# A change to a kernel

A Trainium2 kernel in raw Bass. Each change is traced through the code before it is run; then its result is given, and at the end why.

## The inputs

From the reference program:

~~~python
kernel_name = 'mk_decoder_preln_d2_seqx_r8_70d41b'
~~~

The reference program's inputs, by name, type and shape:

~~~text
x: float32 [64, 128, 128]
ctx_1024: float32 [64, 77, 128]
mask_BxS2_ik0: int32 [64, 77]
L0_attn_w_qkv: float32 [384, 128]
L0_attn_b_qkv: float32 [384]
L0_attn_w_out: float32 [128, 128]
L0_attn_b_out: float32 [128]
L0_xattn_ln_g: float32 [128]
L0_xattn_ln_b: float32 [128]
L0_xattn_Wq: float32 [128, 1024]
L0_xattn_Wkv: float32 [128, 2048]
L0_xattn_Wm: float32 [128, 1024]
L0_xattn_Wo: float32 [1024, 128]
L0_xattn_bo: float32 [128]
L0_ffn_router_w: float32 [8, 128]
L0_ffn_w1: float32 [8, 128, 512]
L0_ffn_b1: float32 [8, 512]
L0_ffn_w2: float32 [8, 512, 128]
L0_ffn_b2: float32 [8, 128]
L1_attn_W1: float32 [128, 512]
L1_attn_b1: float32 [512]
L1_attn_W2: float32 [128, 128]
L1_attn_b2: float32 [128]
L1_attn_gamma: float32 [128]
L1_attn_beta: float32 [128]
L1_xattn_Wq: float32 [128, 128]
L1_xattn_bq: float32 [128]
L1_xattn_Wk: float32 [128, 128]
L1_xattn_bk: float32 [128]
L1_xattn_Wv: float32 [128, 128]
L1_xattn_bv: float32 [128]
L1_xattn_Wo: float32 [128, 128]
L1_xattn_bo: float32 [128]
L1_ffn_w_gate: float32 [352, 128]
L1_ffn_w_up: float32 [352, 128]
L1_ffn_w_down: float32 [128, 352]
~~~

## The kernel

This version passes the check below. Parts that the changes do not touch are left out, as marked.

~~~python
from contextlib import ExitStack
import numpy as np
import concourse.bass as bass
from concourse import mybir
F32 = mybir.dt.float32
BF16 = mybir.dt.bfloat16
I32 = mybir.dt.int32
U32 = mybir.dt.uint32
ALU = mybir.AluOpType
ACT = mybir.ActivationFunctionType
AX = mybir.AxisListType
B, S, D = 64, 128, 128
H, DH = 16, 8
NG, NU = 4, 4
CK = 77
XH, XD = 16, 64
INNER = XH * XD
NP = XH // 2
E, FF = 8, 512
CAP = -(-3 * B * S // (2 * E))
GI = 352
# ... lines 22 to 25 left out
def due(value):
    return not isinstance(value, int) or value > 0
def inside(b):
    return not isinstance(b, int) or 0 <= b < B
class Memory:
# ... lines 31 to 38 left out
    def sbuf(self, name, shape, dt=F32):
        return self.ctx.enter_context(self.nc.sbuf_tensor(f"{self.stage}_{name}", list(shape), dt))
    def psum(self, name, shape, dt=F32):
        return self.ctx.enter_context(self.nc.psum_tensor(f"{self.stage}_{name}", list(shape), dt))
    def sem(self, name):
        self.sems.append(self.nc.alloc_semaphore(f"{self.stage}_{name}"))
        return self.sems[-1]
def over_sequences(eng, step, n=B, head=2, tail=2):
    for b in range(head):
        step(b, b % 2, False)
    with eng.Fori(head // 2, (n - tail) // 2) as j:
        for r in range(2):
# ... lines 51 to 56 stand in the diff
    with eng.Fori(head // 4, (n - tail) // 4) as j:
        for r in range(4):
            step(4 * j + r, r)
    for b in range(n - tail, n):
        step(b, b % 4)
def wait_for_loads(nc, loaded, pairs):
    with nc.Block() as block:
        @block.sync
        def _(sp):
            sp.wait_ge(loaded, 16 * len(pairs))
def bcast(row, parts=128):
    return row.rearrange("(a n) -> a n", a=1).broadcast_to([parts, row.shape[0]])
class NormBuffers:
    def __init__(self, mem, name="ln"):
        self.stats = mem.sbuf(f"{name}_stats", [128, 2, 6])
# ... lines 72 to 75 left out
        self.stats_done = mem.sem(f"{name}_stats_done")
# ... lines 77 to 79 left out
        self.xn_done = mem.sem(f"{name}_xn_done")
def norm_statistics(dve, ln, x, b, p, waited=False):
    if not waited and due(b - 1):
        dve.wait_ge(ln.xn_done, b - 1)
    dve.bn_stats(ln.stats[:, p], x).then_inc(ln.stats_done, 1)
    dve.wait_ge(ln.stats_done, b + 1)
def norm_moments(dve, ln, p):
    dve.bn_aggr(ln.mv[:, p], ln.stats[:, p]).then_inc(ln.moments_done, 1)
def norm_rsqrt(pool, ln, consts, b, p):
# ... lines 89 to 94 left out
def norm_apply(dve, ln, x, b, p):
    dve.wait_ge(ln.rstd_done, b + 1)
    dve.tensor_scalar(ln.xn[:, p], x, ln.mv[:, p, 0:1], ln.rstd[:, p:p + 1], ALU.subtract, ALU.mult)\
        .then_inc(ln.xn_done, 1)
def causal_attention_weights(mem, w):
    wT = mem.sbuf("wT", [128, 5, 128])
    woT = mem.sbuf("woT", [128, 128])
    bias = mem.sbuf("bias", [128, 4])
    bv = mem.sbuf("bv", [128, 128])
    bo = mem.sbuf("bo", [128, 128])
    rope = mem.sbuf("rope", [128, 4, 128])
    mask32 = mem.sbuf("mask32", [128, NG, 128])
    own = mem.sbuf("own", [128, NU])
    loads = [(wT[:], w["a_wT"]), (woT[:], w["a_woT"]), (bias[:], w["a_bias"]),
# ... lines 109 to 111 left out
def stage_causal_attention(nc, X, w, consts, tiles, later, rest, rest_loaded):
    with ExitStack() as ctx:
        mem = Memory(nc, ctx, "a")
        wT, woT, bias, bv, bo, rope, mask32, own = tiles
        mask = mem.sbuf("mask", [128, NG, 128], BF16)
# ... lines 117 to 119 left out
        kx = mem.sbuf("kx", [128, 2, NU, 128])
        vx = mem.sbuf("vx", [128, 2, NU, 128])
        low = mem.sbuf("low", [128, NG, NU])
        sums = mem.sbuf("sums", [128, NG, NU])
        rec = mem.sbuf("rec", [128, NG, NU])
        pr = mem.sbuf("pr", [128, NG, NU, 128])
        pn = mem.sbuf("pn", [128, NG, NU, 128])
        prT = mem.sbuf("prT", [128, 2, NG, NU, 128])
        oT = mem.sbuf("oT", [128, 128])
        sc = mem.psum("sc", [128, NG, 512])
        tr = mem.psum("tr", [128, 2, 512])
        pf = mem.psum("pf", [128, 512])
        pm = mem.psum("pm", [128, 512])
        p_xT, p_v, p_y, po = pf[:, 0:128], pm[:, 0:128], pm[:, 128:256], pm[:, 256:384]
        ready = mem.sem("ready")
        xT_made, xT_copied = mem.sem("xT_made"), mem.sem("xT_copied")
        proj_made, v_made = mem.sem("proj_made"), mem.sem("v_made")
        turned, roped = mem.sem("turned"), mem.sem("roped")
        kx_made, vx_made = mem.sem("kx_made"), mem.sem("vx_made")
        scored, low_found, exped = mem.sem("scored"), mem.sem("low_found"), mem.sem("exped")
        rec_made, pn_made = mem.sem("rec_made"), mem.sem("pn_made")
        tr_made, prT_act, prT_dve = mem.sem("tr_made"), mem.sem("prT_act"), mem.sem("prT_dve")
        pv_made, oT_made = mem.sem("pv_made"), mem.sem("oT_made")
        y_made, y_added, bo_added = mem.sem("y_made"), mem.sem("y_added"), mem.sem("bo_added")
        ln = NormBuffers(mem, "ln")
        with nc.Block() as block:
            @block.sync
            def _(sp):
                for dst, src in rest:
                    sp.dma_start(dst, src).then_inc(rest_loaded, 16)
                for pairs, loaded in later:
                    for dst, src in pairs:
                        sp.dma_start(dst, src).then_inc(loaded, 16)
            @block.tensor
            def _(pe):
                def transpose_x(b, p):
                    pe.wait_ge(ln.xn_done, b + 1)
                    if due(4 * b):
                        pe.wait_ge(turned, 4 * b)
                    pe.transpose(p_xT, ln.xn[:, p], consts.ident[:]).then_inc(xT_made, 1)
                def project_qk(b):
                    pe.wait_ge(xT_copied, b + 1)
                    for n in range(4):
                        last = pe.matmul(pf[:, 128 * n:128 * n + 128], wT[:, n], xT[:], start=True, stop=True)
                    last.then_inc(proj_made, 1)
                def project_v(b):
                    pe.wait_ge(xT_copied, b + 1)
                    if due(b):
                        pe.wait_ge(vx_made, b)
                    if due(b - 1):
                        pe.wait_ge(y_added, b - 1)
                    pe.matmul(p_v, xT[:], wT[:, 4], start=True, stop=True).then_inc(v_made, 1)
                def score(b, p, half):
                    n = 4 * b + 2 * half
                    if due(n - 2):
                        pe.wait_ge(exped, n - 2)
                    pe.wait_ge(roped, b + 1)
                    pe.wait_ge(kx_made, b + 1)
# ... lines 178 to 195 left out
                def values(b, p):
# ... lines 197 to 207 left out
                def project_out(b):
                    pe.wait_ge(oT_made, b + 1)
                    pe.matmul(p_y, oT[:], woT[:], start=True, stop=True).then_inc(y_made, 1)
# ... lines 211 to 239 left out
            def _(dve):
                def statistics(b, p):
                    if due(b - 1):
                        dve.wait_ge(ln.xn_done, b - 1)
                    dve.bn_stats(ln.stats[:, p], X[:, b]).then_inc(ln.stats_done, 1)
# ... lines 245 to 276 left out
                def invert(b, g):
                    n = 4 * b + g
                    if due(n - 3):
                        dve.wait_ge(pn_made, n - 3)
                    dve.wait_ge(exped, n + 1)
                    dve.reciprocal(rec[:, g], sums[:, g]).then_inc(rec_made, 1)
                def copy_probs(b, p, g):
                    if due(b - 1):
                        dve.wait_ge(pv_made, b - 1)
                    dve.wait_ge(tr_made, 4 * b + g + 1)
                    dve.tensor_copy(prT[:, p, g].rearrange("p u k -> p (u k)"), tr[:, g % 2]).then_inc(prT_dve, 1)
                def copy_out(b):
                    if due(b):
                        dve.wait_ge(y_made, b)
                    dve.wait_ge(pv_made, b + 1)
                    dve.tensor_copy(oT[:], po).then_inc(oT_made, 1)
                def residual(b):
                    dve.wait_ge(bo_added, b + 1)
                    dve.wait_ge(y_made, b + 1)
                    dve.tensor_tensor(X[:, b], p_y, X[:, b], ALU.add).then_inc(y_added, 1)
# ... lines 297 to 365 left out
                def copy_probs(b, p, g):
                    if due(b - 1):
                        act.wait_ge(pv_made, b - 1)
                    act.wait_ge(tr_made, 4 * b + g + 1)
                    act.activation(prT[:, p, g], tr[:, g % 2].rearrange("p (u k) -> p u k", u=NU), ACT.Copy)\
                        .then_inc(prT_act, 1)
# ... lines 372 to 384 left out
                def spread_keys(b, p):
                    pool.wait_ge(roped, b + 1)
                    if due(4 * b - 4):
                        pool.wait_ge(scored, 4 * b - 4)
                    pool.tensor_tensor(kx[:, p], qk[:, p, 1].unsqueeze(1).broadcast_to([128, NU, 128]),
                                       own[:].unsqueeze(2).broadcast_to([128, NU, 128]), ALU.mult).then_inc(kx_made, 1)
# ... lines 391 to 397 left out
                def add_bias(b):
                    pool.wait_ge(ln.xn_done, b + 1)
                    pool.tensor_tensor(X[:, b], X[:, b], bo[:], ALU.add).then_inc(bo_added, 1)
# ... lines 401 to 427 left out
    bo = mem.sbuf("bo", [128, 128])
# ... lines 429 to 433 left out
    loads = [(wq[:].rearrange("p a b -> p (a b)"), w["b_wq"]),
            (wk[:].rearrange("p a b -> p (a b)"), wkv[:, 0:INNER]),
            (wv[:].rearrange("p a b -> p (a b)"), wkv[:, INNER:2 * INNER]),
            (wm[:].rearrange("p a b -> p (a b)"), w["b_wm"]),
            (wo[:], w["b_wo"].rearrange("(i p) d -> p i d", p=128)),
            (gain[:], w["b_gain"]), (bo[:], bcast(w["b_bo"])), (rwT[:], w["r_wT"]), (tri[:], w["tri"]),
            (rank[:], bcast(w["rank"])), (base[:], bcast(w["base"]))]
    return (wq, wk, wv, wm, wo, gain, bo, rwT, tri, rank, base), loads
def stage_memory_attention(nc, X, w, consts, tiles):
    KN = S + CK
    NJ = 4
    with ExitStack() as ctx:
        mem = Memory(nc, ctx, "b")
        wq, wk, wv, wm, wo, gain, bo, rwT, tri, rank, base = tiles
# ... lines 448 to 487 left out
        kT = mem.sbuf("kT", [128, 2, NP, KN])
        vt = mem.sbuf("vt", [128, 2, INNER])
        vm = mem.sbuf("vm", [128, 2, INNER])
        low = mem.sbuf("low", [128, 2, 4])
        sums = mem.sbuf("sums", [128, 2, 4])
        rec = mem.sbuf("rec", [128, 2, 4])
        pr = mem.sbuf("pr", [128, 2, 4, 256])
        pn = mem.sbuf("pn", [128, 2, 4, 256])
        prT = mem.sbuf("prT", [128, 2, 2, 2, 2, 128])
        oT = mem.sbuf("oT", [128, 2, NP, 128])
        sc = mem.psum("sc", [128, 2, 2, 512])
        tr = mem.psum("tr", [128, 512])
        pj = mem.psum("pj", [128, 2, 512])
        pm = mem.psum("pm", [128, 512])
        po, p_y = pm[:, 0:256], pm[:, 256:384]
# ... lines 503 to 505 left out
        scored, low_found, exped = mem.sem("scored"), mem.sem("low_found"), mem.sem("exped")
        rec_made, normed = mem.sem("rec_made"), mem.sem("normed")
        tr_made, prT_made = mem.sem("tr_made"), mem.sem("prT_made")
        pv_made, oT_made = mem.sem("pv_made"), mem.sem("oT_made")
        y_made, y_added, bo_added = mem.sem("y_made"), mem.sem("y_added"), mem.sem("bo_added")
        ln = NormBuffers(mem, "ln")
# ... lines 512 to 641 left out
                def project_out(b, p):
                    pe.wait_ge(oT_made, NJ * b + NJ)
                    for i in range(NP):
                        last = pe.matmul(p_y, oT[:, p, i], wo[:, i], start=i == 0, stop=i == NP - 1)
                    last.then_inc(y_made, 1)
# ... lines 647 to 725 left out
                def residual(b):
                    dve.wait_ge(bo_added, b + 1)
                    dve.wait_ge(y_made, b + 1)
                    dve.tensor_tensor(X[:, b], p_y, X[:, b], ALU.add).then_inc(y_added, 1)
# ... lines 730 to 1022 left out
                def add_bias(b):
                    pool.wait_ge(ln.xn_done, b + 1)
                    pool.tensor_tensor(X[:, b], X[:, b], bo[:], ALU.add).then_inc(bo_added, 1)
# ... lines 1026 to 1076 left out
def stage_experts(nc, X, w, consts, tiles):
    T = 4
# ... lines 1079 to 1082 left out
        mem = Memory(nc, ctx, "e")
# ... lines 1084 to 1093 left out
        py = mem.psum("py", [128, 2, 512])
        w_loaded = [mem.sem("w_loaded0"), mem.sem("w_loaded1")]
        x_loaded = [mem.sem("x_loaded0"), mem.sem("x_loaded1")]
        xT_made, xT_copied = mem.sem("xT_made"), mem.sem("xT_copied")
# ... lines 1098 to 1101 left out
        tiles = lambda t: t.rearrange("(g t p) d -> g p t d", t=T, p=128)
# ... lines 1103 to 1200 left out
                def copy_xT(j, k):
                    if due(NF * (N * j + k - 1)):
                        dve.wait_ge(h_made, NF * (N * j + k - 1))
                    dve.wait_ge(xT_made, N * j + k + 1)
                    dve.tensor_copy(xT[:, k % 2], px[:, k % 2]).then_inc(xT_copied, 1)
# ... lines 1206 to 1229 left out
    part = mem.sbuf("part", [128, 3])
    own = mem.sbuf("own", [128, NU])
    loads = [(w1[:].rearrange("p a b -> p (a b)"), w["d_w1"]), (w2[:], w["d_w2"]), (b2[:], bcast(w["d_b2"])),
            (gain[:], w["d_gain"]), (rows[:], w["d_rows"]), (ones[:], w["d_ones"]), (part[:], w["d_part"]),
            (own[:], w["d_own"])]
    return (w1, w2, b2, gain, rows, ones, part, own), loads
def stage_silu_attention(nc, X, w, consts, tiles):
# ... lines 1237 to 1239 left out
    with ExitStack() as ctx:
        mem = Memory(nc, ctx, "d")
        w1, w2, b2, gain, rows, ones, part, own = tiles
        parts = mem.sbuf("parts", [128, 3, 256], BF16)
        rest = mem.sbuf("rest", [128, 256])
        biases = mem.sbuf("biases", [128, 640], BF16)
# ... lines 1246 to 1252 left out
        vx = mem.sbuf("vx", [128, 4, NU, 128])
# ... lines 1254 to 1265 left out
        sc = mem.psum("sc", [128, NG, 512])
        pq = mem.psum("pq", [128, 512])
        po = mem.psum("po", [128, 512])
        px = mem.psum("px", [128, 512])
        pz = mem.psum("pz", [128, 512])
        p_v, p_qku, p_z, p_y = pq[:, 0:128], pq[:, 128:512], pz[:, 0:128], pz[:, 128:256]
# ... lines 1272 to 1277 left out
        eps_added, rstd_done, xn_done = mem.sem("eps_added"), mem.sem("rstd_done"), mem.sem("xn_done")
        xT_made, xT_copied, proj_made = mem.sem("xT_made"), mem.sem("xT_copied"), mem.sem("proj_made")
        qk_acted, vx_made, qx_made = mem.sem("qk_acted"), mem.sem("vx_made"), mem.sem("qx_made")
        scored, at_made, pv_made = mem.sem("scored"), mem.sem("at_made"), mem.sem("pv_made")
        zT_made, y_made = mem.sem("zT_made"), mem.sem("y_made")
        const_added, y_added = mem.sem("const_added"), mem.sem("y_added")
        steps = dict(n=B + 2, head=4, tail=10)
        with nc.Block() as block:
            @block.tensor
            def _(pe):
                def transpose_x(b, p):
                    pe.wait_ge(xn_done, b + 1)
                    if due(b):
                        pe.wait_ge(xT_copied, b)
                    pe.transpose(px[:, 0:128], xn[:, p], consts.ident[:]).then_inc(xT_made, 1)
# ... lines 1293 to 1348 left out
            def _(act):
                def copy_xT(b, p):
                    if due(b - 1):
                        act.wait_ge(proj_made, b - 1)
                    act.wait_ge(xT_made, b + 1)
                    act.activation(xT[:, p], px[:, 0:128], ACT.Copy).then_inc(xT_copied, 1)
# ... lines 1355 to 1360 left out
                def spread_values(b, r):
# ... lines 1362 to 1392 left out
            def _(dve):
# ... lines 1394 to 1400 left out
                def statistics(b, p):
                    dve.bn_stats(x_stats[:, p], X[:, b]).then_inc(x_seen, 1)
# ... lines 1403 to 1411 left out
                def spread_queries(b, r):
                    if due(b - 1):
                        dve.wait_ge(scored, b - 1)
                    dve.wait_ge(qk_acted, b + 1)
                    dve.tensor_tensor(qx[:, r % 2], qku[:, r, 0].unsqueeze(1).broadcast_to([128, NU, 128]),
                                      own[:].unsqueeze(2).broadcast_to([128, NU, 128]), ALU.mult).then_inc(qx_made, 1)
                def gate_z(b, r):
                    if due(b):
                        dve.wait_ge(y_made, b)
                    dve.wait_ge(pv_made, b + 1)
                    dve.scalar_tensor_tensor(out=zT[:], in0=po[:, 0:128], scalar=1.0 / S, in1=qku[:, r, 2],
                                             op0=ALU.mult, op1=ALU.mult).then_inc(zT_made, 1)
                def residual(b, p):
                    dve.wait_ge(const_added, b + 1)
                    dve.wait_ge(rstd_done, b + 7)
                    dve.scalar_tensor_tensor(out=X[:, b], in0=p_y, scalar=rstd[:, p, 1:2], in1=X[:, b],
                                             op0=ALU.mult, op1=ALU.add).then_inc(y_added, 1)
# ... lines 1429 to 1481 left out
                dve.memset(vx[:], 0.0).then_inc(zeroed, 1)
                dve.wait_ge(zeroed, 1)
                for b in range(AHEAD):
                    dve.wait_ge(early_fetched[b], 16)
                    dve.scalar_tensor_tensor(out=X[:, b], in0=early[:, b], scalar=consts.gate[:, b:b + 1],
                                             in1=X[:, b], op0=ALU.mult, op1=ALU.add).then_inc(combined, 1)
                    if b < LEAD:
# ... lines 1489 to 1491 left out
                        statistics(b, b % 2)
# ... lines 1493 to 1498 left out
            def _(pool):
                def add_const(b):
                    pool.wait_ge(xn_done, b + 1)
                    pool.tensor_tensor(X[:, b], X[:, b], const[:], ALU.add).then_inc(const_added, 1)
                def fetch(b, dst, offset, sem):
                    pool.indirect_dma_start(out=dst, out_offset=None, in_=answers,
                                            in_offset=bass.IndirectOffsetOnAxis(ap=offset, axis=0),
                                            bounds_check=E * CAP - 1, oob_is_err=False).then_inc(sem, 16)
                def invert(n, p):
                    pool.wait_ge(moments_done, n + 1)
                    pool.tensor_tensor(var_eps[:, p], mv[:, p, :, 1], consts.eps[:].broadcast_to([128, 2]), ALU.add)\
                        .then_inc(eps_added, 1)
                    pool.wait_ge(eps_added, n + 1)
                    pool.tensor_tensor(rstd[:, p], var_eps[:, p], consts.minus_half[:].broadcast_to([128, 2]), ALU.pow)\
                        .then_inc(rstd_done, 1)
                def step(b, r):
# ... lines 1515 to 1522 left out
                    if inside(b + 4) or inside(b - 2):
                        invert(b + 4, r % 2)
# ... lines 1525 to 1527 left out
                    fetch(b, got[:, b % 4], consts.get_slot[:, b:b + 1], fetched[b % 4])
                for b in range(LEAD):
                    invert(b, b % 2)
                pool.wait_ge(prepared, 10)
                over_fours(pool, step, **steps)
def context_attention_weights(mem, w):
    wT = mem.sbuf("wT", [128, 3, 128])
    woT = mem.sbuf("woT", [128, 128])
# ... lines 1536 to 1552 stand in the diff
        cT = mem.sbuf("cT", [128, 2, CK])
# ... lines 1554 to 1574 stand in the diff
        proj_made, v_made = mem.sem("proj_made"), mem.sem("v_made")
# ... lines 1576 to 1584 stand in the diff
        with nc.Block() as block:
            @block.sync
            def _(sp):
                def step(b, p, last):
                    if due(b - 1):
                        sp.wait_ge(v_made, b - 1)
                    sp.dma_start(cT[:, p], w["ctxT"][b]).then_inc(c_loaded[p], 16)
                over_sequences(sp, step)
            @block.tensor
            def _(pe):
                def transpose_x(b, p):
                    pe.wait_ge(ln.xn_done, b + 1)
                    if due(2 * b):
                        pe.wait_ge(qk_made, 2 * b)
                    pe.transpose(p_xT, ln.xn[:, p], consts.ident[:]).then_inc(xT_made, 1)
                def project_qk(b, p):
                    pe.wait_ge(c_loaded[p], 8 * b + 16 if p == 0 else 8 * b + 8)
                    pe.wait_ge(xT_copied, b + 1)
                    pe.matmul(pf[:, 0:128], wT[:, 0], xT[:], start=True, stop=True)
                    pe.matmul(pf[:, 128:128 + CK], wT[:, 1], cT[:, p], start=True, stop=True).then_inc(proj_made, 1)
# ... lines 1605 to 1786 stand in the diff
                    if due(b):
# ... lines 1788 to 1868 stand in the diff
class Fp4Buffers:
    def __init__(self, mem, name, v, t, power=None):
        n, nb = v.shape[1], t.shape[1]
        self.v, self.t = v, t
        self.on_act = power is None
        self.n = 5 if self.on_act else 6
        self.scale = mem.sbuf(f"{name}_scale", [128, 2, nb])
        self.power = mem.sbuf(f"{name}_power", [128, n])[:] if self.on_act else power
# ... lines 1877 to 1887 left out
def per_block(t):
    return t.unsqueeze(2).broadcast_to([t.shape[0], t.shape[1], QB])
def fp4_step(dve, f, x, b, p, k):
# ... lines 1891 to 1896 left out
    if k == 1:
        if due(b - 1):
            dve.wait_ge(f.q_done, b - 1)
        op = dve.tensor_scalar(f.scale[:, p], f.t, 1.0 / 6.0, 1e-12, ALU.mult, ALU.max)
    if k == 2:
        op = dve.reciprocal(f.t, f.scale[:, p])
    if k == 3:
        if due(b):
            dve.wait_ge(f.sum_done, b)
        op = dve.tensor_tensor(blocks(f.v), blocks(x), per_block(f.t), ALU.mult)
# ... lines 1907 to 1910 left out
    if k == 5:
        if due(b - 1):
            dve.wait_ge(f.round_done, b - 1)
        op = dve.tensor_scalar(f.magic[:, p], f.power, 1.0, FP4_MAGIC, ALU.max, ALU.mult)
    op.then_inc(f.steps, 1)
def fp4_magic(act, f, consts, b, p):
# ... lines 1917 to 1922 left out
    act.activation(f.magic[:, p], f.magic[:, p], ACT.Identity, bias=consts.magic[:, 1:2]).then_inc(f.magic_done, 1)
# ... lines 1924 to 1932 left out
def fp4_round(eng, f, b, p, q_read):
    if due(b):
        eng.wait_ge(f.q_done, b)
    eng.wait_ge(f.sum_done, b + 1)
    eng.tensor_tensor(f.rounded[:], f.sum[:, p], f.magic[:, p], ALU.subtract).then_inc(f.round_done, 1)
    if due(b - 1):
        eng.wait_ge(q_read, b - 1)
    eng.wait_ge(f.round_done, b + 1)
    eng.tensor_tensor(blocks(f.q[:, p]), blocks(f.rounded[:]), per_block(f.scale[:, p]), ALU.mult)\
        .then_inc(f.q_done, 1)
def fp4_weights_raw(mem, w):
    raw = mem.sbuf("raw", [128, 3, 3 * 128])
    loads = [(raw[:, 2, 0:GI], w["g_down"])]
# ... lines 1946 to 1948 left out
def stage_fp4_ffn(nc, X, w, consts, tiles):
    with ExitStack() as ctx:
        mem = Memory(nc, ctx, "g")
        wT = mem.sbuf("wT", [128, 2, GI])
# ... lines 1953 to 1960 left out
        pm, ph = pt[:, 384:512], pt[:, 0:384]
        pg = mem.psum("pg", [128, 512])
        pu = mem.psum("pu", [128, 2, 512])
        py = mem.psum("py", [128, 512])
# ... lines 1965 to 1967 left out
        xT_made, xT_copied = mem.sem("xT_made"), mem.sem("xT_copied")
        gu_made, gated_done, h_done = mem.sem("gu_made"), mem.sem("gated_done"), mem.sem("h_done")
        hT_made, hT_copied = mem.sem("hT_made"), mem.sem("hT_copied")
        y_made, y_added, stored = mem.sem("y_made"), mem.sem("y_added"), mem.sem("stored")
# ... lines 1972 to 1975 left out
        ln = NormBuffers(mem, "ln")
# ... lines 1977 to 1980 left out
        with nc.Block() as block:
            @block.sync
            def _(sp):
                rows = w["out"].rearrange("b t d -> t b d")
                for n in range(B // 8):
                    sp.wait_ge(y_added, 8 * n + 8)
# ... lines 1987 to 2021 left out
                def step(b, p, last):
                    if inside(b + 1):
                        up(b + 1, 1 - p)
                    if inside(b - 1):
                        down(b - 1, 1 - p)
# ... lines 2027 to 2030 left out
            def _(act):
                def normalise(b, p):
# ... lines 2033 to 2035 left out
                    act.activation(ln.xn[:, p], X[:, b], ACT.Identity, bias=shift[:, p:p + 1],
                                   scale=ln.rstd[:, p:p + 1]).then_inc(ln.xn_done, 1)
                def copy_xT(b):
                    if due(b):
                        act.wait_ge(gu_made, b)
                    act.wait_ge(xT_made, b + 1)
                    act.activation(xT[:], pm, ACT.Copy).then_inc(xT_copied, 1)
# ... lines 2043 to 2077 left out
                def residual(b):
                    dve.wait_ge(y_made, b + 1)
                    dve.tensor_tensor(X[:, b], py[:, 0:128], X[:, b], ALU.add).then_inc(y_added, 1)
# ... lines 2081 to 2150 left out
    pf = mem.psum("pf", [128, 512])
    fp4 = Fp4Buffers(mem, "w", pf[:, 0:NW], pf[:, NW:NW + NW // QB])
    pt = mem.psum("pt", [128, 2, 512])
    made, copied = mem.sem("made"), mem.sem("copied")
# ... lines 2155 to 2184 left out
        self.ident = mem.sbuf("ident", [128, 128])
        self.ident_bf = mem.sbuf("ident_bf", [128, 128], BF16)
# ... lines 2187 to 2198 left out
        mem = Memory(nc, ctx, "all")
        w = w | {n: nc.dram_tensor(n, (E * CAP, D), F32, kind="Internal").ap() for n in ("scratch_x", "scratch_y")}
        X = mem.sbuf("X", [128, B, D])
        consts = Consts(mem)
# ... lines 2203 to 2211 left out
        loads, rest = [eighths[0], (consts.ident[:], w["ident"])], eighths[1:]
# ... lines 2213 to 2232 left out
        stage_causal_attention(nc, X, w, consts, first[1], [(pairs, loaded) for _, _, pairs, loaded in later],
                               rest, rest_loaded)
        for stage, tiles, pairs, loaded in later:
# ... lines 2236 to 2243 left out
    head = feature // DH
# ... lines 2245 to 2255 left out
    scale = -1.0 / np.sqrt(DH)
# ... lines 2257 to 2303 left out
~~~

## The check

Each version is built for the chip and then run in the instruction-level simulator with its race detector on. The run must end, and the outputs must be finite and agree with the reference within bounds. A version can fail by a data race, a semaphore race, a deadlock, NaN or inf, wrong values, a read of memory that it has not written, or a refusal by the build. The simulator fills memory that was never written with NaN and refuses most reads of bytes that still belong to an earlier tile. The race detector takes semaphore waits and drains, with what follows from them, as order. Queue order serves between TensorE's matmuls and transposes, except in the row-tile case below; on another engine it does not order a compute instruction's write after an earlier compute instruction's read, whatever the distance. It also counts as data races, when nothing orders them, two engines on one PSUM bank and 32-partition quadrant, reads included; two matmuls from different row tiles of one tiling mode into one bank and quadrant; and two Pool instructions in which different Q7 cores both read or both write the same 16 partitions, the cores being counted from each operand's start partition. A wait on an engine's compute instruction covers its earlier compute instructions. Most reads of SBUF or PSUM bytes last written under another tensor's name are refused, padding included.

## Change 1, to the kernel above

~~~diff
--- before.py
+++ after.py
@@ -51,6 +51,14 @@
             step(2 * j + r, r, False)
     for b in range(n - tail, n):
         step(b, b % 2, b == n - 1)
+def over_sequences_and_ends(eng, step, before, after, head=2, tail=6):
+    for b in range(-before, head):
+        step(b, b % 2)
+    with eng.Fori(head // 2, (B - tail) // 2) as j:
+        for r in range(2):
+            step(2 * j + r, r)
+    for b in range(B - tail, B + after):
+        step(b, b % 2)
 def over_fours(eng, step, n, head, tail):
     for b in range(head):
         step(b, b % 4)
@@ -1536,17 +1544,17 @@
     bias = mem.sbuf("bias", [128, 2])
     bv = mem.sbuf("bv", [128, 128])
     bo = mem.sbuf("bo", [128, 128])
-    hsel = mem.sbuf("hsel", [128, H])
+    own = mem.sbuf("own", [128, NU])
     mask = mem.sbuf("mask", [128, B, CK], I32)
     loads = [(wT[:], w["f_wT"]), (woT[:], w["f_woT"]), (bias[:], w["f_bias"]), (bv[:], bcast(w["f_bv"])),
-            (bo[:], bcast(w["f_bo"])), (hsel[:], w["hsel"]),
+            (bo[:], bcast(w["f_bo"])), (own[:], w["d_own"]),
             (mask[:].rearrange("p b k -> p (b k)"), bcast(w["mask"].rearrange("b k -> (b k)")))]
-    return (wT, woT, bias, bv, bo, hsel, mask), loads
+    return (wT, woT, bias, bv, bo, own, mask), loads
 def stage_context_attention(nc, X, w, consts, tiles):
     KP = 96
     with ExitStack() as ctx:
         mem = Memory(nc, ctx, "f")
-        wT, woT, bias, bv, bo, hsel, mask = tiles
+        wT, woT, bias, bv, bo, own, mask = tiles
         allowed = mem.sbuf("allowed", [128, B, CK])
         valid = mem.sbuf("valid", [128, B])
         neg = mem.sbuf("neg", [128, 2, CK], BF16)
@@ -1554,21 +1562,21 @@
         xT = mem.sbuf("xT", [128, 128])
         qT = mem.sbuf("qT", [128, 2, 128])
         kT = mem.sbuf("kT", [128, 2, CK])
-        kx = mem.sbuf("kx", [128, 2, NU, NG, CK])
+        kx = mem.sbuf("kx", [128, 2, NU, CK])
+        part = mem.sbuf("part", [128, 128], BF16)
         vx = mem.sbuf("vx", [128, 2, NU, 128])
-        low = mem.sbuf("low", [128, 2, NG])
-        sums = mem.sbuf("sums", [128, 2, NG])
-        rec = mem.sbuf("rec", [128, 2, NG])
-        pr = mem.sbuf("pr", [128, 2, NG, CK])
-        pn = mem.sbuf("pn", [128, 2, NG, KP])
-        prT = mem.sbuf("prT", [128, 2, NG, 128])
+        low = mem.sbuf("low", [128, NG, NU])
+        sums = mem.sbuf("sums", [128, NG, NU])
+        rec = mem.sbuf("rec", [128, NG, NU])
+        pr = mem.sbuf("pr", [128, NG, NU, CK])
+        pn = mem.sbuf("pn", [128, NG, NU, KP])
+        prT = mem.sbuf("prT", [128, 2, NG, NU, 128])
         oT = mem.sbuf("oT", [128, 128])
-        sc = mem.psum("sc", [128, 2, 512])
+        sc = mem.psum("sc", [128, NG, 512])
         tr = mem.psum("tr", [128, 2, 512])
-        po = mem.psum("po", [128, 512])
         pf = mem.psum("pf", [128, 512])
         pm = mem.psum("pm", [128, 512])
-        p_xT, p_v, p_y = pf[:, 256:384], pm[0:CK, 0:128], pm[:, 128:256]
+        p_xT, p_v, p_y, po = pf[:, 256:384], pm[0:CK, 0:128], pm[:, 128:256], pm[:, 256:384]
         ready, found_valid = mem.sem("ready"), mem.sem("found_valid")
         c_loaded = [mem.sem("c_loaded0"), mem.sem("c_loaded1")]
         xT_made, xT_copied = mem.sem("xT_made"), mem.sem("xT_copied")
@@ -1576,9 +1584,8 @@
         neg_made, qk_made = mem.sem("neg_made"), mem.sem("qk_made")
         kx_made, vx_made = mem.sem("kx_made"), mem.sem("vx_made")
         scored, low_found, exped = mem.sem("scored"), mem.sem("low_found"), mem.sem("exped")
-        rec_made = mem.sem("rec_made")
-        pn_even, pn_odd = mem.sem("pn_even"), mem.sem("pn_odd")
-        tr_made, prT_made = mem.sem("tr_made"), mem.sem("prT_made")
+        rec_made, pn_made = mem.sem("rec_made"), mem.sem("pn_made")
+        tr_made, prT_act, prT_dve = mem.sem("tr_made"), mem.sem("prT_act"), mem.sem("prT_dve")
         pv_made, oT_made = mem.sem("pv_made"), mem.sem("oT_made")
         y_made, y_added, bo_added = mem.sem("y_made"), mem.sem("y_added"), mem.sem("bo_added")
         ln = NormBuffers(mem, "ln")
@@ -1605,182 +1612,174 @@
                 def project_v(b, p):
                     if due(b):
                         pe.wait_ge(vx_made, b)
-                    if due(b - 2):
-                        pe.wait_ge(y_added, b - 2)
+                    if due(b - 1):
+                        pe.wait_ge(y_added, b - 1)
                     pe.matmul(p_v, cT[:, p], wT[:, 2], start=True, stop=True).then_inc(v_made, 1)
-                def score(b, p, u):
-                    n = 4 * b + u
-                    if due(n - 1):
-                        pe.wait_ge(exped, n - 1)
+                def score(b, p, half):
+                    n = 4 * b + 2 * half
+                    if due(n - 2):
+                        pe.wait_ge(exped, n - 2)
                     pe.wait_ge(neg_made, b + 1)
                     pe.wait_ge(qk_made, 2 * b + 2)
-                    pe.wait_ge(kx_made, n + 1)
-                    dst = sc[:, u % 2, 0:NG * CK]
-                    pe.matmul(dst, consts.ident_bf[:], neg[:, p].unsqueeze(1).broadcast_to([128, NG, CK]),
-                              start=True, stop=False)
-                    pe.matmul(dst, qT[:, p], kx[:, p, u], start=False, stop=True).then_inc(scored, 1)
-                def transposes(b, p, u):
-                    n = 4 * b + u
-                    if u % 2:
-                        pe.wait_ge(pn_odd, 2 * b + u // 2 + 1)
-                    else:
-                        pe.wait_ge(pn_even, 2 * b + u // 2 + 1)
-                    if due(n - 1):
-                        pe.wait_ge(prT_made, n - 1)
-                    for g in range(NG):
-                        last = pe.transpose(tr[0:KP, u % 2, 128 * g:128 * g + 128], pn[:, u % 2, g], consts.ident[:])
+                    pe.wait_ge(kx_made, b + 1)
+                    for g in (2 * half, 2 * half + 1):
+                        q = slice(32 * g, 32 * g + 32)
+                        pe.matmul(sc[:, g, 0:NU * CK], part[q], neg[q, p].unsqueeze(1).broadcast_to([32, NU, CK]),
+                                  start=True, stop=False, tile_position=(32 * g, 0))
+                    for g in (2 * half, 2 * half + 1):
+                        q = slice(32 * g, 32 * g + 32)
+                        last = pe.matmul(sc[:, g, 0:NU * CK], qT[q, p], kx[q, p].rearrange("p u k -> p (u k)"),
+                                         start=False, stop=True, tile_position=(32 * g, 0))
+                    last.then_inc(scored, 2)
+                def transposes(b, g):
+                    copied = prT_dve if g % 2 else prT_act
+                    pe.wait_ge(pn_made, 4 * b + g + 1)
+                    if due(2 * b + g // 2):
+                        pe.wait_ge(copied, 2 * b + g // 2)
+                    for u in range(NU):
+                        last = pe.transpose(tr[0:KP, g % 2, 128 * u:128 * u + 128], pn[:, g, u], consts.ident[:])
                     last.then_inc(tr_made, 1)
-                def values(b, p, u):
-                    pe.wait_ge(prT_made, 4 * b + u + 1)
-                    if u == 0:
-                        pe.wait_ge(vx_made, b + 1)
-                        if due(b):
-                            pe.wait_ge(oT_made, b)
-                    for g in range(NG):
-                        q = slice(32 * g, 32 * g + 32)
-                        last = pe.matmul(po[q, 0:128], vx[0:KP, p, u, q], prT[0:KP, u % 2, g],
-                                         start=u == 0, stop=u == NU - 1, tile_position=(0, 32 * g))
+                def values(b, p):
+                    pe.wait_ge(prT_act, 2 * b + 2)
+                    pe.wait_ge(prT_dve, 2 * b + 2)
+                    pe.wait_ge(vx_made, b + 2 if inside(b + 1) else b + 1)
+                    if due(b):
+                        pe.wait_ge(oT_made, b)
+                    for u in range(NU):
+                        for g in range(NG):
+                            q = slice(32 * g, 32 * g + 32)
+                            last = pe.matmul(po[q], vx[0:KP, p, u, q], prT[0:KP, p, g, u],
+                                             start=u == 0, stop=u == NU - 1, tile_position=(0, 32 * g))
                     last.then_inc(pv_made, 1)
                 def project_out(b):
                     pe.wait_ge(oT_made, b + 1)
-                    pe.wait_ge(vx_made, b + 3 if not isinstance(b, int) else min(b + 3, B))
                     pe.matmul(p_y, oT[:], woT[:], start=True, stop=True).then_inc(y_made, 1)
-                def step(b, p, last):
+                def step(b, p):
                     if inside(b + 1):
                         project_v(b + 1, 1 - p)
-                    for u in range(NU):
-                        transposes(b, p, u)
-                        if u == 0:
-                            score(b, p, 3)
-                        elif inside(b + 1):
-                            score(b + 1, 1 - p, u - 1)
-                        if u == 1 and inside(b + 2):
-                            transpose_x(b + 2, p)
-                        if u == 2 and inside(b - 1):
-                            project_out(b - 1)
-                        if u == 2 and inside(b + 2):
-                            project_qk(b + 2, p)
-                        if u > 0:
-                            values(b, p, u - 1)
-                        elif inside(b - 1):
-                            values(b - 1, 1 - p, NU - 1)
-                    if last:
-                        values(b, p, NU - 1)
+                    if inside(b):
+                        transposes(b, 2)
+                    if inside(b + 2):
+                        project_qk(b + 2, p)
+                    if inside(b):
+                        transposes(b, 3)
+                    if inside(b + 1):
+                        score(b + 1, 1 - p, 1)
+                    if inside(b):
+                        values(b, p)
+                    if inside(b + 1):
+                        transposes(b + 1, 0)
+                    if inside(b + 3):
+                        transpose_x(b + 3, 1 - p)
+                    if inside(b):
                         project_out(b)
-                pe.wait_ge(ready, 3)
-                transpose_x(0, 0)
-                project_qk(0, 0)
-                project_v(0, 0)
-                transpose_x(1, 1)
-                project_qk(1, 1)
-                for u in range(3):
-                    score(0, 0, u)
-                over_sequences(pe, step, tail=4)
+                    if inside(b + 2):
+                        score(b + 2, p, 0)
+                    if inside(b + 1):
+                        transposes(b + 1, 1)
+                pe.wait_ge(ready, 4)
+                over_sequences_and_ends(pe, step, 3, 0)
             @block.vector
             def _(dve):
-                def biases(b, p):
+                def statistics(b, p):
+                    if due(b - 1):
+                        dve.wait_ge(ln.xn_done, b - 1)
+                    dve.bn_stats(ln.stats[:, p], X[:, b]).then_inc(ln.stats_done, 1)
+                def scale_q(b, p):
                     if due(4 * b - 4):
                         dve.wait_ge(scored, 4 * b - 4)
                     dve.tensor_scalar(neg[:, p], allowed[:, b], 0.5, -NEG, ALU.is_lt, ALU.mult).then_inc(neg_made, 1)
                     dve.wait_ge(proj_made, b + 1)
                     dve.tensor_scalar(qT[:, p], pf[:, 0:128], bias[:, 0:1], -DH ** -0.5, ALU.add, ALU.mult)\
                         .then_inc(qk_made, 1)
-                    if due(4 * b - 4):
-                        dve.wait_ge(kx_made, 4 * b - 4)
+                def bias_k(b, p):
+                    if due(b - 1):
+                        dve.wait_ge(kx_made, b - 1)
                     dve.tensor_scalar(kT[:, p], pf[:, 128:128 + CK], bias[:, 1:2], None, ALU.add).then_inc(qk_made, 1)
                 def spread_values(b, p):
                     dve.wait_ge(v_made, b + 1)
-                    if due(4 * b - 4):
-                        dve.wait_ge(pv_made, 4 * b - 4)
+                    if due(b - 1):
+                        dve.wait_ge(pv_made, b - 1)
                     out = vx[0:CK, p].rearrange("p u (g v d) -> p u v g d", v=NU, d=DH)
                     pick = lambda t: t.rearrange("p (g u d) -> p u g d", u=NU, d=DH)
                     for u in range(NU):
                         op = dve.tensor_tensor(out[:, u, u], pick(p_v)[:, u], pick(bv[0:CK])[:, u], ALU.add)
                     op.then_inc(vx_made, 1)
-                def lowest(b, u):
-                    n = 4 * b + u
-                    if due(n - 1):
-                        dve.wait_ge(exped, n - 1)
-                    dve.wait_ge(scored, n + 1)
-                    dve.tensor_reduce(low[:, u % 2], sc[:, u % 2, 0:NG * CK].rearrange("p (g k) -> p g k", g=NG),
+                def lowest(b, g):
+                    n = 4 * b + g
+                    if due(n - 3):
+                        dve.wait_ge(exped, n - 3)
+                    dve.wait_ge(scored, n - g % 2 + 2)
+                    dve.tensor_reduce(low[:, g], sc[:, g, 0:NU * CK].rearrange("p (u k) -> p u k", u=NU),
                                       AX.X, ALU.min).then_inc(low_found, 1)
-                def invert(b, u):
-                    n = 4 * b + u
-                    if due(2 * b + u // 2):
-                        if u % 2:
-                            dve.wait_ge(pn_odd, 2 * b + u // 2)
-                        else:
-                            dve.wait_ge(pn_even, 2 * b + u // 2)
+                def invert(b, g):
+                    n = 4 * b + g
+                    if due(n - 3):
+                        dve.wait_ge(pn_made, n - 3)
                     dve.wait_ge(exped, n + 1)
-                    dve.reciprocal(rec[:, u % 2], sums[:, u % 2]).then_inc(rec_made, 1)
-                def divide_odd(b, u):
-                    n = 4 * b + u
-                    if due(n - 1):
-                        dve.wait_ge(tr_made, n - 1)
-                    dve.wait_ge(rec_made, n + 1)
-                    dve.tensor_tensor(pn[:, 1, :, 0:CK], pr[:, 1],
-                                      rec[:, 1].unsqueeze(2).broadcast_to([128, NG, CK]), ALU.mult)\
-                        .then_inc(pn_odd, 1)
+                    dve.reciprocal(rec[:, g], sums[:, g]).then_inc(rec_made, 1)
+                def copy_odd(b, p, g):
+                    if due(b - 1):
+                        dve.wait_ge(pv_made, b - 1)
+                    dve.wait_ge(tr_made, 4 * b + g + 1)
+                    dve.tensor_copy(prT[0:KP, p, g].rearrange("p u k -> p (u k)"), tr[0:KP, g % 2]).then_inc(prT_dve, 1)
                 def copy_out(b):
                     if due(b):
                         dve.wait_ge(y_made, b)
-                    dve.wait_ge(pv_made, 4 * b + 4)
-                    dve.tensor_scalar(oT[:], po[:, 0:128], valid[:, bass.ds(b, 1)], None, ALU.mult).then_inc(oT_made, 1)
+                    dve.wait_ge(pv_made, b + 1)
+                    dve.tensor_scalar(oT[:], po, valid[:, bass.ds(b, 1)], None, ALU.mult).then_inc(oT_made, 1)
                 def residual(b):
                     dve.wait_ge(bo_added, b + 1)
                     dve.wait_ge(y_made, b + 1)
                     dve.tensor_tensor(X[:, b], p_y, X[:, b], ALU.add).then_inc(y_added, 1)
-                def step(b, p, last):
-                    invert(b, 1)
-                    divide_odd(b, 1)
-                    lowest(b, 3)
+                def step(b, p):
+                    if inside(b):
+                        spread_values(b, p)
+                        lowest(b, 1)
+                    if inside(b - 1):
+                        copy_odd(b - 1, 1 - p, 3)
+                    if inside(b):
+                        invert(b, 0)
+                    if inside(b + 1):
+                        scale_q(b + 1, 1 - p)
+                    if inside(b):
+                        lowest(b, 2)
+                    if inside(b + 1):
+                        bias_k(b + 1, 1 - p)
+                    if inside(b):
+                        lowest(b, 3)
                     if inside(b - 1):
                         copy_out(b - 1)
-                    invert(b, 2)
-                    if inside(b + 3):
-                        norm_statistics(dve, ln, X[:, b + 3], b + 3, 1 - p)
+                    if inside(b):
+                        invert(b, 1)
+                    if inside(b + 5):
+                        statistics(b + 5, 1 - p)
+                    if inside(b):
+                        invert(b, 2)
+                    if inside(b + 5):
+                        dve.wait_ge(ln.stats_done, b + 6)
+                    if inside(b + 4):
+                        if due(b + 3):
+                            dve.wait_ge(xT_made, b + 3)
+                        norm_apply(dve, ln, X[:, b + 4], b + 4, p)
+                    if inside(b + 5):
+                        norm_moments(dve, ln, 1 - p)
+                    if inside(b - 1):
+                        residual(b - 1)
+                    if inside(b):
+                        invert(b, 3)
                     if inside(b + 1):
                         lowest(b + 1, 0)
-                        spread_values(b + 1, 1 - p)
-                    if inside(b + 3):
-                        norm_moments(dve, ln, 1 - p)
-                    invert(b, 3)
-                    divide_odd(b, 3)
-                    if inside(b + 1):
-                        lowest(b + 1, 1)
-                    if inside(b - 1):
-                        residual(b - 1)
-                    if inside(b + 2):
-                        biases(b + 2, p)
-                    if inside(b + 1):
-                        invert(b + 1, 0)
-                        lowest(b + 1, 2)
-                    if inside(b + 3):
-                        dve.wait_ge(xT_made, b + 2)
-                        norm_apply(dve, ln, X[:, b + 3], b + 3, 1 - p)
-                    if last:
-                        copy_out(b)
-                        residual(b)
+                    if inside(b):
+                        copy_odd(b, p, 1)
                 dve.memset(vx[:], 0.0).then_inc(ready, 1)
+                dve.memset(part[:], 1.0 / 32).then_inc(ready, 1)
                 dve.memset(pn[:], 0.0).then_inc(ready, 1)
                 dve.tensor_scalar(allowed[:], mask[:], 0.0, None, ALU.not_equal).then_inc(ready, 1)
-                dve.wait_ge(ready, 3)
+                dve.wait_ge(ready, 4)
                 dve.tensor_reduce(valid[:], allowed[:], AX.X, ALU.max).then_inc(found_valid, 1)
                 dve.wait_ge(found_valid, 1)
-                for b in (0, 1, 2):
-                    norm_statistics(dve, ln, X[:, b], b, b % 2)
-                    norm_moments(dve, ln, b % 2)
-                    if due(b - 1):
-                        dve.wait_ge(xT_made, b - 1)
-                    norm_apply(dve, ln, X[:, b], b, b % 2)
-                biases(0, 0)
-                spread_values(0, 0)
-                biases(1, 1)
-                for u in range(3):
-                    lowest(0, u)
-                    if u == 0:
-                        invert(0, 0)
-                over_sequences(dve, step, tail=4)
+                over_sequences_and_ends(dve, step, 5, 1)
             @block.scalar
             def _(act):
                 def copy_xT(b):
@@ -1788,81 +1787,66 @@
                         act.wait_ge(proj_made, b)
                     act.wait_ge(xT_made, b + 1)
                     act.activation(xT[:], p_xT, ACT.Copy).then_inc(xT_copied, 1)
-                def exponentials(b, u):
-                    n = 4 * b + u
-                    if due(2 * b + u // 2):
-                        if u % 2:
-                            act.wait_ge(pn_odd, 2 * b + u // 2)
-                        else:
-                            act.wait_ge(pn_even, 2 * b + u // 2)
+                def exponentials(b, g):
+                    n = 4 * b + g
+                    if due(n - 3):
+                        act.wait_ge(pn_made, n - 3)
                     act.wait_ge(low_found, n + 1)
-                    for g in range(NG):
-                        op = act.activation(pr[:, u % 2, g], sc[:, u % 2, CK * g:CK * g + CK], ACT.Exp,
-                                            bias=low[:, u % 2, g:g + 1], scale=-1.0,
-                                            accum_out=sums[:, u % 2, g:g + 1])
+                    for u in range(NU):
+                        op = act.activation(pr[:, g, u], sc[:, g, CK * u:CK * u + CK], ACT.Exp,
+                                            bias=low[:, g, u:u + 1], scale=-1.0, accum_out=sums[:, g, u:u + 1])
                     op.then_inc(exped, 1)
-                def copy_probs(b, u):
-                    if due(4 * b + u - 1):
-                        act.wait_ge(pv_made, 4 * b + u - 1)
-                    act.wait_ge(tr_made, 4 * b + u + 1)
-                    act.activation(prT[0:KP, u % 2], tr[0:KP, u % 2].rearrange("p (g k) -> p g k", g=NG),
-                                   ACT.Copy).then_inc(prT_made, 1)
-                def step(b, p, last):
-                    for u in range(NU):
-                        if u < 2:
-                            exponentials(b, u + 2)
-                        elif inside(b + 1):
-                            exponentials(b + 1, u - 2)
-                        copy_probs(b, u)
-                        if u == 1 and inside(b + 2):
-                            copy_xT(b + 2)
-                act.wait_ge(ready, 3)
-                copy_xT(0)
-                copy_xT(1)
-                exponentials(0, 0)
-                exponentials(0, 1)
-                over_sequences(act, step, tail=4)
+                def copy_even(b, p, g):
+                    if due(b - 1):
+                        act.wait_ge(pv_made, b - 1)
+                    act.wait_ge(tr_made, 4 * b + g + 1)
+                    act.activation(prT[0:KP, p, g], tr[0:KP, g % 2].rearrange("p (u k) -> p u k", u=NU), ACT.Copy)\
+                        .then_inc(prT_act, 1)
+                def step(b, p):
+                    if inside(b - 1):
+                        copy_even(b - 1, 1 - p, 0)
+                    if inside(b + 1):
+                        copy_xT(b + 1)
+                    if inside(b):
+                        exponentials(b, 0)
+                    if inside(b - 1):
+                        copy_even(b - 1, 1 - p, 2)
+                    if inside(b):
+                        for g in range(1, NG):
+                            exponentials(b, g)
+                act.wait_ge(ready, 4)
+                over_sequences_and_ends(act, step, 1, 1)
             @block.gpsimd
             def _(pool):
-                def spread_keys(b, p, u):
+                def spread_keys(b, p):
                     pool.wait_ge(qk_made, 2 * b + 2)
-                    if due(4 * b - 8 + u + 1):
-                        pool.wait_ge(scored, 4 * b - 8 + u + 1)
-                    pool.tensor_tensor(kx[:, p, u], kT[:, p].unsqueeze(1).broadcast_to([128, NG, CK]),
-                                       hsel[:, NG * u:NG * u + NG].unsqueeze(2).broadcast_to([128, NG, CK]),
-                                       ALU.mult).then_inc(kx_made, 1)
-                def divide_even(b, u):
-                    n = 4 * b + u
-                    if due(n - 1):
-                        pool.wait_ge(tr_made, n - 1)
+                    if due(4 * b - 4):
+                        pool.wait_ge(scored, 4 * b - 4)
+                    pool.tensor_tensor(kx[:, p], kT[:, p].unsqueeze(1).broadcast_to([128, NU, CK]),
+                                       own[:].unsqueeze(2).broadcast_to([128, NU, CK]), ALU.mult).then_inc(kx_made, 1)
+                def divide(b, g):
+                    n = 4 * b + g
+                    if due(n - 3):
+                        pool.wait_ge(tr_made, n - 3)
                     pool.wait_ge(rec_made, n + 1)
-                    pool.tensor_tensor(pn[:, 0, :, 0:CK], pr[:, 0],
-                                       rec[:, 0].unsqueeze(2).broadcast_to([128, NG, CK]), ALU.mult)\
-                        .then_inc(pn_even, 1)
+                    pool.tensor_tensor(pn[:, g, :, 0:CK], pr[:, g], rec[:, g].unsqueeze(2).broadcast_to([128, NU, CK]),
+                                       ALU.mult).then_inc(pn_made, 1)
                 def add_bias(b):
                     pool.wait_ge(ln.xn_done, b + 1)
                     pool.tensor_tensor(X[:, b], X[:, b], bo[:], ALU.add).then_inc(bo_added, 1)
-                def step(b, p, last):
+                def step(b, p):
+                    if inside(b + 4):
+                        add_bias(b + 4)
+                    if inside(b + 5):
+                        norm_rsqrt(pool, ln, consts, b + 5, 1 - p)
                     if inside(b + 1):
-                        spread_keys(b + 1, 1 - p, 1)
-                    add_bias(b)
-                    divide_even(b, 2)
+                        divide(b + 1, 0)
+                    if inside(b + 2):
+                        spread_keys(b + 2, p)
                     if inside(b + 1):
-                        spread_keys(b + 1, 1 - p, 2)
-                    if inside(b + 3):
-                        norm_rsqrt(pool, ln, consts, b + 3, 1 - p)
-                    if inside(b + 1):
-                        spread_keys(b + 1, 1 - p, 3)
-                        divide_even(b + 1, 0)
-                    if inside(b + 2):
-                        spread_keys(b + 2, p, 0)
-                for b in (0, 1, 2):
-                    norm_rsqrt(pool, ln, consts, b, b % 2)
-                for u in range(NU):
-                    spread_keys(0, 0, u)
-                spread_keys(1, 1, 0)
-                divide_even(0, 0)
-                over_sequences(pool, step, tail=4)
+                        for g in range(1, NG):
+                            divide(b + 1, g)
+                over_sequences_and_ends(pool, step, 5, 0)
 FP4_SHRINK = 1.0 - 2.0 ** -24
 FP4_MAGIC = 1.5 * 2.0 ** 22
 EXPONENT_BITS = 0x7F800000
~~~

### Trace

1. The hunks, in order.
- `over_sequences_and_ends`: new driver, b from -before to B+after-1, Fori over j from 1 to 28 (b = 2..57), tail 58 on.
- Weights: `hsel` becomes `own` [128, NU], loaded from `w["d_own"]`.
- Buffers: `kx` [128,2,4,77]; `part` bf16; `low/sums/rec/pr/pn` one slot per g; `prT` two slots per b; `sc` four banks; `po` moves into `pm[:, 256:384]`.
- Semaphores: `pn_made`, `prT_act`, `prT_dve` replace `pn_even/pn_odd/prT_made`.
- PE, DVE, ACT and Pool bodies are rewritten around g (head group, row tile) instead of u.

2. PSUM: `sc` 4, `tr` 2, `pf` 1, `pm` 1 make 8 banks of 2 KiB. This is exactly the 16 KiB. SBUF per partition: `pr` grows from 2*4*77*4 = 2464 to 4928, `pn` from 3072 to 6144, `prT` from 4096 to 16384, and `kx` falls from 9856 to 2464. Net growth is about 10.5 KiB. The total cannot be formed from the printed lines. Stage a holds buffers of the same kind, none smaller (`pr`, `pn` 8 KiB each, `prT` 16 KiB), beside the later tiles' weights, so these three names alone take no more here than there.

3. Driver parity. Fori passes r as p with b = 2j + r, so parity matches. Python's -3 % 2 = 1 also matches. With tail=6 the loop's largest b is 57; `inside(b + 5)` returns True for a non-int, and 57+5 = 62 is in range. The lowest b is 2, and `inside(b - 1)` holds. `due` returns True for symbols; the smallest argument, b - 1 at b = 2, is 1. For `exped` n-2 = 6 or more.

4. `c_loaded[p]` in `project_qk`: `8 * b + 16 if p == 0 else 8 * b + 8`. At b=0: 16; b=1: 16; b=2: 32; b=3: 32. The sp loader waits `v_made >= b-1` before loading b. The load into slot p overwrites cT of b-2, whose K projection must be done. `v_made` = b-1 means V(b-2) done. Is K(b-2) earlier on PE than V(b-2)? PE step c runs `project_v(c+1)` first and `project_qk(c+2)` later, so K(b-2), in step b-4, precedes V(b-2), in step b-3. V also needs its own `cT`: no wait of its own, but K(b) already waited `c_loaded`. For b=0: K(0) is in step -2, V(0) in step -1. This closes at `sp.wait_ge(v_made, b - 1)`.

5. PE trips. Step -3: `transpose_x(0)`. Step -2: K(0), `transpose_x(1)`, score(0, half 0). Step -1: V(0), K(1), score(0,1), transposes(0,0), `transpose_x(2)`, score(1,0), transposes(0,1). Step 0: V(1), transposes(0,2), K(2), transposes(0,3), score(1,1), values(0), transposes(1,0), transpose_x(3), out(0), score(2,0), transposes(1,1).
`transpose_x(1)` with p=1-p at b=-2: p=0, so 1, right.

6. Does the startup cycle? `transpose_x(1)` waits `qk_made` 2, from DVE `scale_q(0)` and `bias_k(0)`, both in DVE step -1. DVE step -5: stats(0), moments(0). Step -4: stats(1), apply(0), moments(1). Step -3: stats(2), apply(1), moments(2). Step -2: stats(3), apply(2), moments(3), with `due(b + 3)` = xT_made 1. Step -1: `scale_q(0)`, `bias_k(0)`, stats(4), xT_made 2, apply(3), moments(4), lowest(0,0). `xT_made` 2 needs `qk_made` 2, issued before in that step. `scale_q(0)` needs `proj_made` 1: PE K(0) in step -2 needs `xT_copied` 1 from ACT step -1, which waits `xT_made` 1. No cycle.
Is `bn_aggr` covered on `stats_done`? `dve.wait_ge(ln.stats_done, b + 6)` stands between: stats(b+5) increments to b+6.

7. DVE ready chain: four instructions, three memsets and a `tensor_scalar`, increment `ready`; `wait_ge(ready, 4)` matches on PE, ACT and DVE. Pool does not wait on `ready`. Pool's first `pn` write is `divide(0,0)`, after `rec_made`, which follows the DVE wait. `part` of 1/32 in bf16 is exact.

8. Score arithmetic. Bias matmul for tile g contracts 32 partitions of 1/32 with `neg[q]`, whose rows are all the same since the mask is broadcast: it gives the bias once. `part[q]` gives 128 output columns; `neg` is bf16. Then `qT[q]` by `kx[q]`, where `own` keeps one head u per 8-partition group in each 32. Head 4g+u lies at partitions 32g+8u. `own`'s values are unprinted; stage d uses the same product with [128, NU], and stage a's `own` serves the same masking. 308 columns fit a bank. Row tiles write different banks by g: the issue order 0,1,0,1 keeps each bank to one row tile. Output [128] partitions, position (32g, 0), legal.

9. `scored` increments by 2 per half on the last. At half h: value 4b+2h+2. `lowest` waits `n - g%2 + 2`: g=0 gives 4b+2, g=1 4b+2, g=2 4b+4. Does the last matmul (g odd) cover g even? The Trainium skill's TensorE page says MATMULs complete in program order. Overwrite of `sc`: score n=4b+2half waits `exped` n-2, i.e. 4(b-1)+2half+2, both banks of the previous b read by ACT. `lowest` read precedes `exped` through `low_found`.

10. Pool `spread_keys(b)` overwrites `kx[:, p]` of b-2; `scored >= 4b-4` = 4(b-2)+4. `neg`: the same wait. `qT[:, p]`: same wait, before. `kT[:, p]` waits `kx_made` b-1. `kx_made` on PE is b+1. Correct.

11. `pf`: K(b) writes columns 0..204, overwriting b-1's. It waits `xT_copied` b+1, which follows `xT_made` b+1, which waited `qk_made` 2b. So `scale_q(b-1)` and `bias_k(b-1)` are done. ACT's copy of `p_xT` is done too. `transpose_x(b+1)` against DVE reading bank `pf`: waits `qk_made` 2(b+1). Closed.

12. `pm` bank now holds v, y and po. Accesses: V by PE on quadrants 0-2 (77 rows), read by `spread_values`; values into all quadrants, read by `copy_out`; y read by `residual`. V(b+1) in step b follows out(b-1) from step b-1; needs `residual(b-1)` done: argument b+1, so `y_added` >= b = (b-1)+1. `copy_out(b-1)` is earlier. Closed. values(b) waits `vx_made` b+2: `spread_values(b+1)` done. At b=63, b+1. out(b) waits `oT_made` b+1: `copy_out(b)` done reading. V(0): nothing before. Every PE write to `pm` thus finds readers finished. Does a DVE read meet a PE write? Reader waits follow each write: `spread_values(b+1)` on `v_made`, while the next PE write, values(b), waits. `residual(b)` against V(b+2): `y_added` b+1 waited. Closed.

13. Accumulation in `po`: u=0 with `start=True` clears bits by bank and quadrant; v and y hold no open group. Column tiles g write different quadrants, row position 0 with 96 rows K. `vx[0:KP]`: rows 77..95 are zero from the memset and `prT` rows 77..95 come from `pn`'s zeroed padding. Finite.

14. `tr`: transposes(b,g) bank g%2, waits `copied` 2b + g//2. g=2: 2b+1, the g=0 copy. g=0 of b+1: 2(b+1), the g=2 copy. ACT does even, DVE odd, on separate banks. `tr[0:KP, g % 2]` reads 512 columns, all written by four transposes. The `prT` slot of b-2: `pv_made` b-1. Closed.

15. `pr`/`sums`: `exponentials(n)` waits `pn_made` n-3, that is n-4's divide done. `low[:, g]` rewrite waits `exped` n-3. `rec` waits `pn_made` n-3. `pn` rewrite waits `tr_made` n-3: transposes of n-4. Order of `tr_made` on PE: 0,1 | 2,3, monotonic. Pool order: divide(b+1, 0), then 1..3. DVE invert order: 0,1,2,3. All agree with counts.

16. Middle trip deadlock, step b. DVE: spread_values(b) (V(b), PE step b-1), lowest(b,1), copy_odd(b-1,3) (transposes(b-1,3), PE step b-1, needing Pool divide(b-1,3), invert(b-1,3) DVE step b-1), invert(b,0) (ACT exp(b,0), fed by lowest(b,0) DVE b-1), scale_q(b+1) needing K(b+1), PE step b-1, and scored 4b (old). lowest(b,2) needs score(b,1), PE step b-1 after transposes(b-1,3). copy_out(b-1) needs values(b-1), PE step b-1, which waits `vx_made` b+1, from spread_values(b), and `prT_dve` 2b from copy_odd(b-1,3): both earlier. transposes(b,0) on PE b-1 needs divide(b,0), Pool step b-1, after invert(b,0).
Pool step b-1: add_bias(b+3) needs xn_done b+4, applied in DVE b-1; norm_rsqrt(b+4) needs moments(b+4), DVE b-1; then divide(b,0). DVE step b invert(b,0) does not await it. apply(b+4) waits `xT_made` b+3, transpose_x(b+3) argument: PE step b's is transpose_x(b+3), making b+4; b+3 means transpose_x(b+2), PE step b-1, after transposes(b,0). It waits `qk_made` 2b+4, bias_k(b+1), before in DVE b. residual(b-1) needs out(b-1), PE b-1. lowest(b+1,0) needs score(b+1,0), PE b-1, after `kx_made` b+2: Pool step b-1 spread_keys(b+1), after `qk_made`. copy_odd(b,1) needs transposes(b,1), PE b-1, needing divide(b,1), Pool b-1, tr_made 4b-2. Fine; `prT_dve` 2b comes earlier.

17. ACT step b: copy_even(b-1,0), copy_xT(b+1), exp(b,0), copy_even(b-1,2), exp(b,1..3). transposes(b-1,0) is PE b-2. copy_xT(b+1) needs `xT_made` b+2, PE step b-2; K(b+1), PE b-1, comes after transposes(b-1,2), which needs copy_even(b-1,0) earlier. copy_even(b-1,2) needs transposes(b-1,2), PE b-1. exp(b,1) waits pn_made 4b-2, transposes unaffected. score(b+1,0), PE b-1, waits `exped` 4b+2: exp(b,1), fed by lowest(b,1) in DVE b. No loop.

18. `X` and norm buffers. `statistics(b+5)` writes `stats` slot 1-p; its last reader, moments(b+3), precedes apply(b+3) on DVE; wait `xn_done` b+4 covers it. add_bias(b+4) writes X[:, b+4] after apply; residual waits `bo_added`. `norm_moments(b+5)` rewrites `mv` slot of b+3, read by apply(b+3) and Pool rsqrt(b+3): DVE passed `xn_done` b+4 (apply(b+3), hence `rstd_done`). `rstd` rewrite by Pool follows moments(b+5), itself after that. `xn` slot: apply(b+4) overwrites b+2, `xT_made` b+3 covers it.

19. Ends. DVE runs to b=64: copy_odd(63,3), copy_out(63), residual(63). ACT to 64: copy_even(63,0), copy_even(63,2). PE to 63: values(63), out(63). Pool to 63 and all divides through 63. In the tail, b=58..63, `inside` trims each call past 63. `valid[:, bass.ds(b, 1)]` with b int is unchanged.

20. Operand legality: `neg[q, p].unsqueeze(1).broadcast_to([32, NU, CK])` is a moving operand with zero step, as the removed form was. bf16 `part` and `neg` pair, then fp32 `qT` and `kx`; two dtypes in one accumulation group also stood before. Pool operands are all SBUF. `spread_values` copies 77 rows; `copy_out` reads `po` [128,128] in PSUM with one PSUM tensor. `d_own` is declared for stage d's loads, so the name exists; whether its row values are 0/1 is unprinted, though `spread_queries` uses it as a mask in the same way.

21. Weighing: no fault was found. The riskiest new access is `po` sharing bank `pm` with v and y, closed by `pe.wait_ge(vx_made, b + 2 if inside(b + 1) else b + 1)` together with `y_added` b - 1 and `oT_made` b + 1. The remaining doubts are SBUF space and `own`'s contents. The forecast is a pass.

Verdict before the run: it passes the check (chance of passing: 83 in 100).

### Result

The version passed the check. It also gave the right result on a Trainium2 chip.

## Why change 1 passed

A near version failed with a data race:

~~~text
RaceCondition: Single-core race (core 0)
READ(f_ln_stats) without proper synchronization with prior op WRITE(f_ln_stats) which is DVE instruction #5616, but this READ is only synchronized with DVE instructions through #5615.
Prior Instruction I-10597 : DVE BNStats wait:S[f_found_valid]>=1 out=[dt.float32@f_ln_stats_set:[[12, 128], [1, 6]]] in=[dt.float32@all_X_set:[[8192, 128], [1, 128]]]  update:S[f_ln_stats_done]++1
Current Instruction I-10598 : DVE BNStatsAggregate out=[dt.float32@f_ln_mean_var_set:[[4, 128], [1, 2]]] in=[dt.float32@f_ln_stats_set:[[12, 128], [1, 6]]]  update:S[f_ln_moments_done]++1
~~~

From that version to this one:

~~~diff
--- before.py
+++ after.py
@@ -1757,6 +1757,9 @@
                     if inside(b):
                         invert(b, 2)
+                    if inside(b + 5):
+                        dve.wait_ge(ln.stats_done, b + 6)
                     if inside(b + 4):
-                        dve.wait_ge(xT_made, b + 3) if due(b + 3) else None
+                        if due(b + 3):
+                            dve.wait_ge(xT_made, b + 3)
                         norm_apply(dve, ln, X[:, b + 4], b + 4, p)
                     if inside(b + 5):
~~~

The place that breaks most easily is a same-engine read on DVE. `statistics` issues `dve.bn_stats(ln.stats[:, p], X[:, b])` with only an increment of `stats_done`, and `norm_moments` reads the same slot with `bn_aggr` and has no wait of its own. The removed code called `norm_statistics`, which ends in `dve.wait_ge(ln.stats_done, b + 1)`; the new split leaves that wait to `step`.

In this version `dve.wait_ge(ln.stats_done, b + 6)` stands between `statistics(b + 5, 1 - p)` and `norm_moments(dve, ln, 1 - p)`. Statistics for sequence b+5 bring the count to b+6, so the wait covers exactly that write, and it stands in every step where `inside(b + 5)` holds.

The near version lacked these two lines. Its message names the pair: BNStats writing `f_ln_stats` as DVE instruction #5616, and BNStatsAggregate reading it, synchronized only through #5615. The writer's wait on `f_found_valid` places it likely in the first step, b = -5, where no other DVE instruction lies between the two.

The deciding rule comes from the message: queue order on DVE does not make the read safe. The Trainium skill's VectorE page agrees that DRAIN does not make a same-engine read-after-write safe without a semaphore. The rewritten `xT_made` line behaves as before.

The trace in hindsight. The forecast was right. Step 6 decided it: it asked whether `bn_aggr` is covered on `stats_done` and quoted the wait with the right count, b+6. The last step nevertheless ranked the `po`, v and y sharing of bank `pm` as riskiest; that closes too, by the waits it names and, at `values` of sequence 63, where no later `project_v` carries the `y_added` wait, by `pe.wait_ge(prT_dve, 2 * b + 2)`: the last `copy_odd` follows `residual(62)` on DVE.

Step 2's "Net growth is about 10.5 KiB" holds once the small buffers are counted. Its own four buffers give +2464, +3072, +12288 and -7392, or 10432 bytes, which is 10.2 KiB; `part` adds 256 and `low`, `sums`, `rec` 96, while `own` saves 48, giving 10736 bytes, or 10.5 KiB.

One false step: step 3 says that the smallest `due` argument in the loop, "b - 1 at b = 2, is 1". `copy_odd` and `copy_even` are called with b - 1 and wait for `pv_made` at their own b - 1, so at b = 2 that argument is 0. A wait for 0 holds nothing back, so the forecast is not affected.

Step 2 rested on left-out lines for the space total, and steps 8 and 20 on the unprinted values of `d_own`. The pass settles that the space fits and that the values serve as the mask.

To carry over. When a helper that ends in its own semaphore wait is split so that other DVE work can come between, check that the wait, or another wait or a drain that covers the write, stands before the reader, in the first trip too, where the work between is absent.
